# A change to a kernel

A Trainium2 kernel in raw Bass. Each change is traced through the code before it is run; then its result is given, and at the end why.

## The inputs

The reference program's inputs, by name, type and shape:

~~~text
x: float32 [4, 256, 256]
itok_BxS_13_99985: int32 [4, 256]
ctx_2048: float32 [4, 256, 256]
itok_BxS_0_1023: int32 [4, 256]
mask_BxSx4224_bf0: bool [4, 256, 528]
L0_ffn_gate_w: float32 [256, 768]
L0_ffn_up_w: float32 [256, 768]
L0_ffn_down_w: float32 [768, 256]
L0_ffn_gate_scale: float32 [768]
L0_ffn_up_scale: float32 [768]
L0_ffn_down_scale: float32 [256]
L1_ffn_w1: float32 [704, 256]
L1_ffn_w2: float32 [256, 704]
L1_ffn_w3: float32 [704, 256]
L2_xattn_wq: float32 [256, 256]
L2_xattn_wk: float32 [256, 256]
L2_xattn_wv: float32 [256, 256]
L2_xattn_wo: float32 [256, 256]
L2_ffn_gate_w: float32 [1024, 256]
L2_ffn_gate_b: float32 [1024]
L2_ffn_val_w: float32 [1024, 256]
L2_ffn_val_b: float32 [1024]
L2_ffn_out_w: float32 [256, 1024]
L2_ffn_out_b: float32 [256]
L3_xattn_W_kvc: float32 [256, 64]
L3_xattn_W_dq: float32 [256, 96]
L3_xattn_W_uq: float32 [96, 2048]
L3_xattn_W_qr: float32 [96, 1024]
L3_xattn_W_uk: float32 [64, 2048]
L3_xattn_W_kr: float32 [64, 64]
L3_xattn_W_uv: float32 [64, 2048]
L3_xattn_W_o: float32 [2048, 256]
L3_ffn_gate_w: float32 [256, 64]
L3_ffn_gate_proj_w: float32 [64, 256, 96]
L3_ffn_up_proj_w: float32 [64, 256, 96]
L3_ffn_down_proj_w: float32 [64, 96, 256]
~~~

## The kernel

This version passes the check below. Parts that the changes do not touch are left out, as marked.

~~~python
from contextlib import ExitStack
import numpy as np
import concourse.bass as bass
from concourse import mybir
F32 = mybir.dt.float32
F32R = mybir.dt.float32r
BF16 = mybir.dt.bfloat16
F16 = mybir.dt.float16
FP8 = mybir.dt.float8e4
I32 = mybir.dt.int32
U32 = mybir.dt.uint32
ALU = mybir.AluOpType
ACT = mybir.ActivationFunctionType
AX = mybir.AxisListType
P = 128
NT = 8
# ... lines 17 to 19 left out
HALF = 1536.0
MAGIC_HALF = MAGIC + 0x6600
FAR = -float(2.0 ** 100)
E7 = 64
CAP = 192
FIRST, LAST = 4, 62
ROW = D + 2 * E7
NONE = 8 * 1024
RSC = float(1.0 / np.sqrt(np.float32(32)))
SC4 = 1.0 / 16.0
SC6 = float(np.float32(1.0) / np.sqrt(np.float32(192)))
WN = (("w1", 1408, 704 * 256), ("w3", 1408, 704 * 256), ("w2", 1536, 704 * 256), ("g2", 2048, 1 << 18),
      ("v2", 2048, 1 << 18), ("o2", 2048, 1 << 18))
class Count:
    def __init__(self, sem, base):
        self.sem, self.base = sem, base
    def at(self, n):
        return self.sem, self.base + n
class Signals:
    def __init__(self, nc, ctx):
        self.nc, self.ctx = nc, ctx
        self.sems, self.value = {}, {}
    def __call__(self, name, n):
        if name not in self.sems:
            self.sems[name] = self.ctx.enter_context(self.nc.semaphore(name))
            self.value[name] = 0
        c = Count(self.sems[name], self.value[name])
        self.value[name] += n
        return c
class Mem:
    pass
class Room:
    def __init__(self, nc, at):
        self.nc, self.at = nc, at
    def __call__(self, name, shape, dt=F32):
        n = 1
        for d in shape[1:]:
            n *= d
        n *= {F32: 4, F32R: 4, I32: 4, U32: 4, BF16: 2, FP8: 1}[dt]
        t = self.nc.alloc_sbuf_tensor_at(name, shape, dt, offset=self.at)
        self.at += (n + 31) // 32 * 32
        assert self.at <= self.nc.sbuf_usable_end
        return t
def both(whole, low, a, e):
    whole.append(Room(a.nc, a.at)(f"w7f{e}", [P, 640]))
    low.append(a(f"w7l{e}", [P, 640], F32R))
NW, NX, NY = 12, 8, 4
def memory(nc, ctx, m):
    m.B = [ctx.enter_context(nc.psum_tensor(f"bank{i}", [P, 512], F32)) for i in range(8)]
    m.buf_in = nc.dram_tensor("slots_in", [E7 * CAP + 1024, ROW], F32, kind="Internal").ap()
    m.buf_out = nc.dram_tensor("rows_out", [NONE, D], F32, kind="Internal").ap()
    m.buf_bias = nc.dram_tensor("bias_parts", [3, 2048], BF16, kind="Internal").ap()
    a = Room(nc, (nc.sbuf_base + 31) // 32 * 32)
    m.X = a("X", [P, NT, D])
    hn = a.at
    m.HN = a("HN", [P, NT, D])
    m.ident, m.ones, m.before = [a(n, [P, P]) for n in ("ident", "ones", "before")]
    m.identb = a("identb", [P, P], BF16)
# ... lines 78 to 84 stand in the diff
    m.ids, m.seg = a("ids", [P, NT], I32), a("seg", [P, NT], I32)
    m.ge, m.em = a("ge", [P, 3, NT]), a("em", [P, 4, NT])
    m.HTh, m.HTl = [a("HT" + n, [P, 2, 1024], F32R) for n in "hl"]
    after_turned = a.at
    m.CTh, m.CTl = [a("CT" + n, [P, 4, 2, D], F32R) for n in "hl"]
    m.rsum = a("rsum", [P, 12])
    m.gw, m.rw = a("gw", [P, 6]), a("rw", [P, 6])
    m.bc = [a(f"bc{i}", [P, 2, 8]) for i in range(3)]
    m.bcp = a("bcp", [P, 3, 2, 8], BF16)
    ternary = a.at
    m.QW = {name: a("q_" + name, [P, cols], BF16) for name, cols, _ in WN}
    rest = a.at
    a = Room(nc, rest)
    m.CNh, m.CNl = [a("CN" + n, [P, NT, D], F32R) for n in "hl"]
    m.ax_at = (a.at, a.at + 8192)
    m.axh, m.axl = [a("x2" + n, [P, 4, 2 * D], F32R) for n in "hl"]
    second = a.at
    m.xraw = a("xraw", [P, 4, 2 * D])
    context = a.at
    m.CN = a("CN", [P, NT, D])
    m.CT = a("CT", [P, 4, 2, D])
    after_context = a.at
    m.w0 = a("w0", [P, 3, 1536], F32R)
    m.gs, m.us = a("gs", [P, 6]), a("us", [P, 6])
    m.dsb = a("dsb", [P, D])
    first = a.at
    a = Room(nc, first)
    m.w0raw = a("w0raw", [P, 3, 1536])
    m.w0q = a("w0q", [P, 3, 1536], FP8)
    m.sl = [a(f"sl{i}", [P, 512]) for i in range(2)]
    m.u0 = [a(f"u0{i}", [P, 2, 512]) for i in range(2)]
    m.u0h, m.u0l = [[a(f"u0{n}{i}", [P, 2, 512], F32R) for i in range(2)] for n in "hl"]
    a = Room(nc, first)
    m.sg0 = [a(f"sg{i}", [P, 512]) for i in range(2)]
    m.hf = [a(f"hf{i}", [P, 512]) for i in range(3)]
    m.hh, m.hl = [a("h" + n, [P, 9, 512], F32R) for n in "hl"]
    m.tmp = [a(f"tmp{i}", [P, D]) for i in range(2)]
    a = Room(nc, after_context)
    m.nm2 = [a(f"nm2{i}", [P, 2]) for i in range(6)]
    m.p2 = [a(f"p2{i}", [P, 2, 256]) for i in range(6)]
    m.hnsh, m.hnsl = [[a(f"hns{n}{i}", [P, D], F32R) for i in range(3)] for n in "hl"]
    over = Room(nc, context)
    m.pt2 = [over(f"pt2{i}", [P, 2, 256]) for i in range(4)] + [a(f"pt2{i}", [P, 2, 256]) for i in range(4, 8)]
    m.at2 = [a(f"at2{i}", [P, 256]) for i in range(2)]
    m.su2, m.ri2 = [[a(f"{n}2{i}", [P, 2, 4]) for i in range(2)] for n in ("su", "ri")]
    raws = a.at
    m.raw = [a(f"raw{i}", [P, 2048]) for i in range(3)]
    factors = second + 77952 + 4096 + 1024 + 512
    a = Room(nc, raws)
    m.f1 = ffn_memory(a, a, a, a, "l1f", 704, False)
    a = Room(nc, second)
    m.qth, m.qtl = [a("qt" + n, [P, 2, 1024], F32R) for n in "hl"]
    m.kth, m.ktl = [a("kt" + n, [P, 2, 1024], F32R) for n in "hl"]
    m.vnh, m.vnl = [a("vn" + n, [P, NT, D], F32R) for n in "hl"]
    m.p4 = [a(f"p4{i}", [P, 512]) for i in range(2)]
    m.pt4h, m.pt4l = [[a(f"pt4{n}{i}", [P, 4, 256], F32R) for i in range(2)] for n in "hl"]
    m.ot4h, m.ot4l = [[a(f"ot4{n}{i}", [P, 2, 256], F32R) for i in range(2)] for n in "hl"]
    m.nm4, m.bi4, m.su4, m.ri4 = [a(n, [P, NT]) for n in ("nm4", "bi4", "su4", "ri4")]
# ... lines 143 to 166 left out
    a.at = al.at
# ... lines 168 to 203 left out
    m.hT32 = Room(nc, hn)("hT32", [P, 2, 1024])
    m.row7 = a("row7", [P, NT, ROW])
    m.wt7 = m.row7[:, :, D:D + E7]
    m.rg = a("rg", [P, 2, 64])
    m.base7 = a("base7", [1, 128])
    m.lo7 = a("lo7", [P, NT, 64])
    m.mk7 = a("mk7", [P, NT * 64], BF16)
    m.oneb, m.beforeb = a("oneb", [P, P], BF16), a("beforeb", [P, P], BF16)
    m.sl7 = a("sl7", [P, NT, 64])
    m.m87, m.s87 = [a(n, [P, NT, 8]) for n in ("m87", "s87")]
    m.si7 = a("si7", [P, NT, 8], U32)
    m.ng7, m.sm7, m.r7 = [a(n, [P, NT]) for n in ("ng7", "sm7", "r7")]
    m.top7, m.fit7 = a("top7", [1, 1]), a("fit7", [1, 1], I32)
    assert a.at <= rest
    a = Room(nc, sixth)
    m.w7h.append(a("w7h3", [P, 640], F32R))
    both(m.w7f, m.w7l, a, 3)
    assert a.at <= seventh
    a = Room(nc, top)
    m.ex7, m.mr7 = a("ex7", [P, NT, 64]), a("mr7", [P, NT, 64])
    a = Room(nc, rest)
    for e in range(NW):
        m.w7h.append(a(f"w7h{FIRST + e}", [P, 640], F32R))
        both(m.w7f, m.w7l, a, FIRST + e)
    m.sg7 = [a(f"sg7{i}", [96, 512]) for i in range(3)]
    m.h7 = [a(f"h7{i}", [96, 512]) for i in range(3)]
    m.h7h, m.h7l = [[a(f"h7{n}{i}", [96, 512], F32R) for i in range(3)] for n in "hl"]
    assert a.at == rest + NW * 5120 + 12 * 2048
    m.xe7 = [a(f"xe7{i}", [96, 2, ROW]) for i in range(NX)]
    m.x7h, m.x7l = [[a(f"x7{n}{i}", [P, 2, CAP], F32R) for i in range(3)] for n in "hl"]
    m.ye7 = [a(f"ye7{i}", [96, 2, D]) for i in range(NY)]
    m.wv7 = a("wv7", [96, LAST - FIRST, 2])
    m.di7 = a("di7", [96, LAST - FIRST, 2], U32)
    assert a.at <= seventh
    a = Room(nc, rest)
    m.rw7 = [a(f"rw7{i}", [P, 8, D]) for i in range(6)]
    assert a.at <= rest + 10 * 5120
    a = Room(nc, rest + NW * 5120 + 18 * 2048)
    m.rw7 += [a(f"rw7{i}", [P, 8, D]) for i in range(6, NT)]
    assert a.at <= seventh
def ffn_memory(a, ax, ag, al, tag, hid, bias):
    f = Mem()
    nh, nk = hid // 2, (hid + 127) // 128
    f.mx, f.mc, f.rc, f.dg, f.du = [al(f"{tag}x{i}", [P, NT]) for i in range(5)]
    f.hmx, f.hmc, f.hrc, f.dh = [al(f"{tag}y{i}", [P, NT]) for i in range(4)]
    f.xf = [ax(f"{tag}xf{i}", [P, D]) for i in range(3)]
    f.xqt = [ax(f"{tag}xqt{i}", [P, 2, P], BF16) for i in range(2)]
    f.sg = [ag(f"{tag}sg{i}", [P, nh]) for i in range(2)]
    f.h = [a(f"{tag}h{i}", [P, hid]) for i in range(3)]
    f.hqt = [a(f"{tag}hqt{i}", [P, nk, P], BF16) for i in range(2)]
    if bias:
        f.r1, f.r2 = [al(f"{tag}r{i}", [P, NT]) for i in range(2)]
        f.r9 = al(f"{tag}r9", [P, NT, 9], BF16)
    return f
def mm3(T, out, lh, ll, rh, rl, first, last, **kw):
    T.matmul(out, lh, rh, start=first, stop=False, **kw)
    T.matmul(out, lh, rl, start=False, stop=False, **kw)
    return T.matmul(out, ll, rh, start=False, stop=last, **kw)
# ... lines 262 to 272 stand in the diff
        V, m = self.nc.vector, self.m
        V.wait_ge(*x)
        V.bn_stats(m.st[:, t, :], m.X[:, t, :]).then_inc(self.bn.sem, 1)
        V.wait_ge(*self.bn.at(t + 1))
        V.bn_aggr(m.mv[:, t, :], m.st[:, t, :]).then_inc(self.mv.sem, 1)
    def vector_var(self, g):
        V, m = self.nc.vector, self.m
        p = slice(2 * g, 2 * g + 2)
        V.wait_ge(*self.mv.at(2 * g + 2))
        V.tensor_scalar(m.ve[:, p], m.mv[:, p, 1], EPS, self.width, ALU.add, ALU.mult).then_inc(self.var.sem, 1)
    def gpsimd_rstd(self, g):
        G, m = self.nc.gpsimd, self.m
        p = slice(2 * g, 2 * g + 2)
        G.wait_ge(*self.var.at(g + 1))
        G.tensor_tensor(m.rs[:, p], m.ve[:, p], m.neghalf[:], ALU.pow).then_inc(self.rstd.sem, 1)
    def vector_apply(self, g):
        V, m = self.nc.vector, self.m
        V.wait_ge(*self.rstd.at(g + 1))
# ... lines 291 to 296 stand in the diff
        if g >= 2:
            T.wait_ge(*self.htl.at(g - 1))
        for c in range(2):
            for j in range(2):
                i = T.transpose(m.B[g % 2][:, c * 256 + j * 128:c * 256 + j * 128 + 128],
                                m.HN[:, 2 * g + j, c * 128:c * 128 + 128], m.ident[:])
        i.then_inc(self.tr.sem, 1)
    def scalar_high(self, g):
        A, m = self.nc.scalar, self.m
        A.wait_ge(*self.tr.at(g + 1))
        A.copy(m.HTh[:, :, 256 * g:256 * g + 256],
               m.B[g % 2][:].rearrange("p (c n) -> p c n", c=2)).then_inc(self.hth.sem, 1)
    def vector_low(self, g):
        V, m = self.nc.vector, self.m
        w = slice(256 * g, 256 * g + 256)
        V.wait_ge(*self.hth.at(g + 1))
        V.tensor_tensor(m.HTl[:, :, w], m.B[g % 2][:].rearrange("p (c n) -> p c n", c=2),
                        m.HTh[:, :, w].bitcast(F32), ALU.subtract).then_inc(self.htl.sem, 1)
    def vector(self, missing, x):
        for g in range(6):
            if g < 4:
                for t in (2 * g, 2 * g + 1):
                    if t >= missing:
                        self.vector_stats(t, x(t))
                self.vector_var(g)
            if 1 <= g < 5:
                self.vector_apply(g - 1)
            if g >= 2:
                self.vector_low(g - 2)
    def vector_rest(self, x):
        self.vector_stats(7, x(7))
        self.vector_var(3)
        self.vector_low(2)
        self.vector_apply(3)
    def gpsimd(self):
        for g in range(4):
            self.gpsimd_rstd(g)
    def tensor(self):
        for g in range(4):
            self.tensor_turn(g)
    def scalar(self):
        for g in range(4):
            self.scalar_high(g)
def begin(nc, io, m, sig):
    m.const = sig("consts", 10)
    m.ld_x = [sig(f"load{g}", 16) for g in range(4)]
    m.ld_ctxT, m.ld_ids, m.ld_ctx, m.ld_seg = [sig(f"load{i}", 16) for i in range(4, 8)]
    m.ld_w0 = [sig(f"load{k}", 16) for k in range(8, 11)]
    m.ld_scale = sig("load11", 48)
    m.zeroed = sig("slots_zeroed", 16 * 8)
    def sync():
        S = nc.sync
        for g in range(4):
            S.dma_start(m.X[:, 2 * g:2 * g + 2, :], io["x"][:, 2 * g:2 * g + 2, :]).then_inc(m.ld_x[g].sem, 16)
        S.dma_start(m.CT[:], io["ctxT"]).then_inc(m.ld_ctxT.sem, 16)
        S.dma_start(m.ids[:], io["ids"]).then_inc(m.ld_ids.sem, 16)
        S.dma_start(m.CN[:], io["ctx"]).then_inc(m.ld_ctx.sem, 16)
        S.dma_start(m.seg[:], io["seg"]).then_inc(m.ld_seg.sem, 16)
# ... lines 355 to 365 left out
        G, c = nc.gpsimd, m.const
        G.memset(m.ident[:], 0.0).then_inc(c.sem, 1)
        G.wait_ge(*c.at(1))
        G.affine_select(out=m.ident[:], in_=m.ident[:], compare_op=ALU.not_equal, fill=1.0, base=0,
                        pattern=[[-1, P]], channel_multiplier=1).then_inc(c.sem, 1)
# ... lines 371 to 377 left out
        G.affine_select(out=m.before[:], in_=m.ones[:], compare_op=ALU.is_ge, fill=0.0, base=-1,
                        pattern=[[1, P]], channel_multiplier=-1).then_inc(c.sem, 1)
# ... lines 380 to 382 left out
def l0x(nc, io, m, sig):
    T, V, A, G, B = nc.tensor, nc.vector, nc.scalar, nc.gpsimd, m.B
    norm = m.norm = Norm(nc, m, sig)
    x = m.x = sig("x", 32)
    done = m.xfinal = lambda t: x.at(16 * (t // 4) + 12 + t % 4 + 1)
    nxt = m.next_norm = Norm(nc, m, sig)
# ... lines 389 to 441 left out
    def vector_masks():
        V.wait_ge(*m.ld_ids.at(16))
        V.tensor_copy(m.idf[:], m.ids[:]).then_inc(em.sem, 1)
        V.wait_ge(*em.at(1))
        for k in range(3):
            V.tensor_scalar(m.ge[:, k, :], m.idf[:], 3125.0 * (k + 1), None, ALU.is_ge).then_inc(em.sem, 1)
        V.wait_ge(*em.at(4))
        V.tensor_scalar(m.em[:, 0, :], m.ge[:, 0, :], -1.0, 1.0, ALU.mult, ALU.add).then_inc(em.sem, 1)
# ... lines 450 to 452 left out
    def vector_add(k):
# ... lines 454 to 456 left out
        for j in range(2):
            b = (0, 1, 6, 7)[(2 * k + j) % 4]
            V.wait_ge(*down.at(2 * k + j + 1))
            for i2 in range(2):
# ... lines 461 to 463 left out
                V.scalar_tensor_tensor(m.X[:, t, :], B[b][:, i2 * 256:i2 * 256 + 256], m.em[:, e, t:t + 1],
                                       m.X[:, t, :], ALU.mult, ALU.add).then_inc(x.sem, 1)
    def vector():
# ... lines 467 to 471 left out
        for k in range(9):
            if k == 5:
                for t in range(4):
                    nxt.vector_stats(t, done(t))
            if k < 8:
                for f in range(2):
                    V.wait_ge(*gate.at(2 * k + f + 1))
                    V.tensor_tensor(m.u0[k % 2][:, f, :], B[bank(k, f)][:], m.sl[f][:],
                                    ALU.mult).then_inc(hid.sem, 1)
# ... lines 481 to 493 left out
def l0f(nc, io, m, sig):
    T, V, A, G, B = nc.tensor, nc.vector, nc.scalar, nc.gpsimd, m.B
    norm, prev = m.next_norm, m.xfinal
# ... lines 497 to 499 left out
    m.next_norm = Norm(nc, m, sig, False, width=32.0)
# ... lines 501 to 556 left out
    def vector_add(n):
        for j in range(2):
            b = 6 + j
            V.wait_ge(*down.at(2 * n + j + 1))
            for i2 in range(2):
# ... lines 562 to 564 left out
                V.tensor_tensor(m.tmp[i2][:], B[b][:, i2 * 256:i2 * 256 + 256], m.dsb[:],
                                ALU.mult).then_inc(scaled.sem, 1)
                V.wait_ge(*scaled.at(t + 1))
                V.tensor_tensor(m.X[:, t, :], m.X[:, t, :], m.tmp[i2][:], ALU.add).then_inc(x.sem, 1)
    def vector():
        norm.vector(4, prev)
        V.wait_ge(*m.ld_scale.at(48))
        for k in range(14):
            if k < 12:
# ... lines 574 to 576 left out
                V.scalar_tensor_tensor(m.hf[k % 3][:], B[3 + 2 * (k % 2)][:], m.us[:, k % 6:k % 6 + 1],
                                       m.sg0[k % 2][:], ALU.mult, ALU.mult).then_inc(hid.sem, 1)
# ... lines 579 to 591 left out
def l1x(nc, io, m, sig):
    T, V, A, G, S, B = nc.tensor, nc.vector, nc.scalar, nc.gpsimd, nc.sync, m.B
    norm, prev = m.next_norm, m.xfinal
    x = m.x = sig("x", NT)
    done = m.xfinal = lambda t: x.at(t + 1)
    nxt = m.next_norm = Norm(nc, m, sig, False)
# ... lines 598 to 648 left out
    def vector_mean(k):
        V.wait_ge(*wsum.at(k + 1))
        V.tensor_scalar(m.gw[:, k:k + 1], B[7][:, 0:1], 1.0 / WN[k][2], EPS, ALU.mult,
# ... lines 652 to 654 left out
    def gpsimd_ternary(k, part):
        name, cols, _ = WN[k]
        r = m.raw[k % 3][:, 0:cols]
        if part == 0:
            G.wait_ge(*wrec.at(k + 1))
            G.tensor_scalar(r, r, m.rw[:, k:k + 1], MAGIC, ALU.mult, ALU.add).then_inc(wround.sem, 1)
            G.wait_ge(*wround.at(2 * k + 1))
            G.tensor_scalar(r, r, MAGIC + 1.0, MAGIC - 1.0, ALU.min, ALU.max).then_inc(wround.sem, 1)
        else:
            G.wait_ge(*wround.at(2 * k + 2))
            G.tensor_scalar(m.QW[name][:], r, -MAGIC, 1.0, ALU.add, ALU.mult).then_inc(m.wq.sem, 1)
# ... lines 666 to 728 left out
    def scalar():
        ffn = m.ahead[704]
        for k in range(20):
# ... lines 732 to 745 left out
            for t in split_tiles(k):
                A.wait_ge(*norm.hn.at(t + 1))
# ... lines 748 to 763 left out
    def vector():
# ... lines 765 to 768 left out
        norm.vector_apply(0)
# ... lines 770 to 773 left out
        for k in range(20):
            if k < 16:
                for odd in range(2):
                    V.wait_ge(*sc.at(2 * k + odd + 1))
                    V.tensor_reduce(m.nm2[2 * (k % 3) + odd][:], B[2 * (k % 2) + odd][:].rearrange(
                        "p (m n) -> p m n", m=2), AX.X, ALU.max, negate=True).then_inc(nm.sem, 1)
# ... lines 780 to 785 left out
                V.wait_ge(*ex.at(4 * t + 4))
                V.reciprocal(m.ri2[t % 2][:], m.su2[t % 2][:]).then_inc(ri.sem, 1)
            if k >= 5 and k % 2:
                t = k // 2 - 2
                if t >= 2:
                    V.wait_ge(*x.at(t - 1))
                V.wait_ge(*rb.at(t + 1))
                V.tensor_tensor(m.at2[t % 2][:], B[6][:, 0:256], m.rb2[t % 2][:], ALU.mult).then_inc(att.sem, 1)
            if k >= 6 and k % 2 == 0:
                nxt.vector_stats(k // 2 - 3, done(k // 2 - 3))
            if k in (9, 13, 17):
                nxt.vector_var((k - 9) // 4)
            if k in (15, 17, 19):
                g = (k - 15) // 2
                V.wait_ge(*hsl.at(2 * g + 2))
                nxt.vector_apply(g)
                if g == 0:
                    V.wait_ge(*m.wq.at(6))
                if g < 2:
                    ffn.vector_max_x(2 * g)
            if 1 <= k < 4:
                norm.vector_apply(k)
    def gpsimd_bias():
        for z in (m.b9, *m.f2.xr):
            G.memset(z[:], 0.0).then_inc(bzero.sem, 1)
        G.wait_ge(*m.biasld.at(48))
        for i in range(2):
            G.tensor_scalar(m.bc[0][:, i, :], m.bc[0][:, i, :], m.rw[:, 3 + i:4 + i], 1.0, ALU.mult,
                            ALU.mult).then_inc(bsplit.sem, 1)
        G.wait_ge(*bsplit.at(2))
        for i in range(3):
            G.tensor_copy(m.bcp[:, i], m.bc[i][:]).then_inc(bsplit.sem, 1)
            if i < 2:
                G.wait_ge(*bsplit.at(2 * i + 3))
                G.tensor_tensor(m.bc[i + 1][:], m.bc[i][:], m.bcp[:, i], ALU.subtract).then_inc(bsplit.sem, 1)
                G.wait_ge(*bsplit.at(2 * i + 4))
    def gpsimd():
        norm.gpsimd()
        for k in range(20):
            for t in split_tiles(k):
                G.wait_ge(*hsh.at(t + 1))
                G.tensor_tensor(m.hnsl[t % 3][:], m.HN[:, t, :], m.hnsh[t % 3][:].bitcast(F32),
                                ALU.subtract).then_inc(hsl.sem, 1)
            if k >= 5 and k % 2:
                t = k // 2 - 2
                G.wait_ge(*att.at(t + 1))
                G.tensor_tensor(m.X[:, t, :], m.at2[t % 2][:], m.X[:, t, :], ALU.add).then_inc(x.sem, 1)
            if 3 <= k < 15:
                gpsimd_ternary((k - 3) // 2, (k - 3) % 2)
            if k in (9, 13, 17):
                nxt.gpsimd_rstd((k - 9) // 4)
            if k in (16, 18):
                m.ahead[704].gpsimd_scales(k - 16)
        m.gpsimd_bias = gpsimd_bias
    return {"tensor": tensor, "scalar": scalar, "vector": vector, "gpsimd": gpsimd, "sync": sync}
def bitffn(nc, io, m, sig, f, hid, names, kidx, missing, bias, beside):
    T, V, A, G, S, B = nc.tensor, nc.vector, nc.scalar, nc.gpsimd, nc.sync, m.B
    nh, nk = hid // 2, (hid + 127) // 128
# ... lines 844 to 850 stand in the diff
    mx, mc, rc, dg, du = [sig(n, 4) for n in ("x_max", "x_clip", "x_recip", "x_gate_scale", "x_up_scale")]
    xq, xt, xqt, dm = [sig(n, NT) for n in ("x_quant", "x_quant_T", "x_quant_T_sbuf", "down")]
    hmx, hmc, hrc, dh, hq, ht, hqt = [sig(n, NT) for n in (
        "h_max", "h_clip", "h_recip", "h_scale", "h_quant", "h_quant_T", "h_quant_T_sbuf")]
    up, gate, hd = [sig(n, 2 * NT) for n in ("up", "gate", "hid_p" if bias else "hid")]
    if bias:
        parts9, xr, xb = sig("x_recip_parts", 20), sig("x_recip_T", NT), sig("x_biased", NT)
    ahead = m.ahead[hid] = Mem()
    def sync():
        S.wait_ge(*prev(NT - 1))
        beside["sync"]()
    def tensor_up(t, halves=(0, 1)):
        T.wait_ge(*xqt.at(t + 1))
        if t == 0:
            T.wait_ge(*m.wq.at(6))
        if bias:
            T.wait_ge(*xr.at(t + 1))
        for c2 in halves:
            bg, bu = 2 + 2 * c2, 3 + 2 * c2
            w = slice(c2 * nh, c2 * nh + nh)
            if t:
                T.wait_ge(*hd.at(2 * (t - 1) + c2 + 1))
            for i, (bank, wt) in enumerate(((bg, wg), (bu, wu))):
                T.matmul(B[bank][:, 0:nh], f.xqt[t % 2][:, 0, :], wt[:, 0, w], start=True, stop=False)
                r = T.matmul(B[bank][:, 0:nh], f.xqt[t % 2][:, 1, :], wt[:, 1, w], start=False, stop=not bias)
                if bias:
                    r = T.matmul(B[bank][:, 0:nh], f.xr[t % 2][:], m.b9[:, i * hid + w.start:i * hid + w.stop],
                                 start=False, stop=True)
            r.then_inc(up.sem, 1)
    def tensor_turn_x(t):
        T.wait_ge(*xq.at(t + 1))
        if t:
            T.wait_ge(*xqt.at(t))
        pb = B[0][:].bitcast(BF16)
        if bias:
            T.wait_ge(*parts9.at(t // 2 * 5 + 5))
            if t == 0:
                T.wait_ge(*m.biasrows.at(48))
            if t:
                T.wait_ge(*xr.at(t))
            T.transpose(pb[0:9, 256:384], f.r9[:, t, :], m.identb[:])
        xl = low_half(f.xf[t % 3][:], D)
        for c in range(2):
            i = T.transpose(pb[:, c * 128:c * 128 + 128], xl[:, c * 128:c * 128 + 128], m.identb[:])
        i.then_inc(xt.sem, 1)
    def tensor_turn_h(t):
        T.wait_ge(*hq.at(t + 1))
        if t:
            T.wait_ge(*hqt.at(t))
        pb, hl = B[6][:].bitcast(BF16), low_half(f.h[t % 3][:], hid)
        for c in range(nk):
            k = min(128, hid - 128 * c)
            i = T.transpose(pb[0:k, c * 128:c * 128 + 128], hl[:, c * 128:c * 128 + k], m.identb[:])
        i.then_inc(ht.sem, 1)
    def tensor_down(t):
        T.wait_ge(*hqt.at(t + 1))
        if t == 0 and bias:
# ... lines 908 to 914 left out
    def tensor():
        for k in range(3, NT + 5):
# ... lines 917 to 926 left out
            if k in (9, 11):
                if bias and k == 11:
                    T.wait_ge(*m.rows_done.at(1))
                nxt.tensor_turn((k - 9) // 2)
# ... lines 931 to 961 left out
    def scalar():
        for k in range(3, NT + 5):
# ... lines 964 to 969 left out
            if k < NT + 1:
                scalar_turned_x(k - 1)
            if k < NT:
                scalar_round_x(k)
            if 4 <= k < NT + 4:
                scalar_turned_h(k - 4)
            if k in (9, 11):
                nxt.scalar_high((k - 9) // 2)
    def vector_max_h(t):
        w = slice(t, t + 1)
        V.wait_ge(*hd.at(2 * t + 2))
        V.tensor_reduce(f.hmx[:, w], f.h[t % 3][:], AX.X, ALU.max, apply_absolute_value=True).then_inc(hmx.sem, 1)
        V.wait_ge(*hmx.at(t + 1))
        V.tensor_scalar(f.hmc[:, w], f.hmx[:, w], EPS, 1.0 / 127.0, ALU.max, ALU.mult).then_inc(hmc.sem, 1)
        V.wait_ge(*hmc.at(t + 1))
        V.reciprocal(f.hrc[:, w], f.hmc[:, w]).then_inc(hrc.sem, 1)
    def vector_up(t):
        if t % 2 == 0:
            V.wait_ge(*du.at(t // 2 + 1))
        if t >= 3:
            V.wait_ge(*ht.at(t - 2))
        for c2 in range(2):
            w = slice(c2 * nh, c2 * nh + nh)
            V.wait_ge(*gate.at(2 * t + c2 + 1))
            V.scalar_tensor_tensor(f.h[t % 3][:, w], B[3 + 2 * c2][:, 0:nh], f.du[:, t:t + 1], f.sg[c2][:], ALU.mult,
                                   ALU.mult).then_inc(hd.sem, 1)
    def vector_max_x(t):
        w, p = slice(t, t + 2), t // 2
        V.wait_ge(*norm.hn.at(t + 2))
        V.tensor_reduce(f.mx[:, w], m.HN[:, w, :], AX.X, ALU.max, apply_absolute_value=True).then_inc(mx.sem, 1)
        V.wait_ge(*mx.at(p + 1))
        V.tensor_scalar(f.mc[:, w], f.mx[:, w], EPS, 1.0 / 127.0, ALU.max, ALU.mult).then_inc(mc.sem, 1)
        V.wait_ge(*mc.at(p + 1))
        V.reciprocal(f.rc[:, w], f.mc[:, w]).then_inc(rc.sem, 1)
    def vector_add(t):
        V.wait_ge(*dm.at(t + 1))
        V.wait_ge(*dh.at(t + 1))
        if bias:
            V.wait_ge(*xb.at(t + 1))
        V.scalar_tensor_tensor(m.X[:, t, :], B[7][:, 0:D], f.dh[:, t:t + 1], m.X[:, t, :], ALU.mult,
                               ALU.add).then_inc(x.sem, 1)
    def vector():
        for t in range(missing, NT):
            norm.vector_stats(t, prev(t))
        norm.vector_var(3)
        vector_up(0)
        for k in range(3, NT + 5):
            if "vector" in beside:
                beside["vector"](k)
            if k < NT + 3:
                vector_max_h(k - 3)
            if k == 4:
                norm.vector_apply(3)
            if k < NT and k % 2 == 0:
                vector_max_x(k)
            if k >= 6:
                nxt.vector_stats(k - 6, done(k - 6))
            if k in (7, 9, 11):
# ... lines 1028 to 1035 stand in the diff
                vector_add(k - 5)
    def gpsimd_scales(t):
        w, p = slice(t, t + 2), t // 2
        G.wait_ge(*mc.at(p + 1))
        if t == 0:
            G.wait_ge(*m.wq.at(6))
        G.tensor_scalar(f.dg[:, w], f.mc[:, w], m.gw[:, kidx[0]:kidx[0] + 1], 1.0, ALU.mult, ALU.mult).then_inc(dg.sem, 1)
        G.tensor_scalar(f.du[:, w], f.mc[:, w], m.gw[:, kidx[1]:kidx[1] + 1], 1.0, ALU.mult, ALU.mult).then_inc(du.sem, 1)
        if bias:
            G.wait_ge(*rc.at(p + 1))
            for i, r in enumerate((f.rc, f.r1, f.r2)):
                G.tensor_copy(f.r9[:, w, 3 * i:3 * i + 3], r[:, w].unsqueeze(2).to_broadcast([P, 2, 3])).then_inc(
                    parts9.sem, 1)
                if i < 2:
                    G.wait_ge(*parts9.at(5 * p + 2 * i + 1))
                    G.tensor_tensor((f.r1, f.r2)[i][:, w], r[:, w], f.r9[:, w, 3 * i], ALU.subtract).then_inc(
                        parts9.sem, 1)
                    G.wait_ge(*parts9.at(5 * p + 2 * i + 2))
    def gpsimd_scale_h(t):
        w = slice(t, t + 1)
        G.wait_ge(*hmc.at(t + 1))
        G.tensor_scalar(f.dh[:, w], f.hmc[:, w], m.gw[:, kidx[2]:kidx[2] + 1], 1.0, ALU.mult, ALU.mult).then_inc(dh.sem, 1)
    def gpsimd_bias(t):
        G.tensor_tensor(m.X[:, t, :], m.X[:, t, :], m.bb[:], ALU.add).then_inc(xb.sem, 1)
    def gpsimd():
        norm.gpsimd_rstd(3)
        if bias:
            G.wait_ge(*m.biasld.at(48))
        for k in range(3, NT + 5):
            if k < NT and k % 2 == 0:
                gpsimd_scales(k)
            if k < NT + 3:
                gpsimd_scale_h(k - 3)
            if bias and k < NT + 3:
# ... lines 1070 to 1075 stand in the diff
    ahead.vector_max_x, ahead.gpsimd_scales = vector_max_x, gpsimd_scales
    parts = {"tensor": tensor, "scalar": scalar, "vector": vector, "gpsimd": gpsimd}
    if bias:
        parts["sync"] = sync
    return parts
def l2x(nc, io, m, sig):
    T, V, A, G, S, B = nc.tensor, nc.vector, nc.scalar, nc.gpsimd, nc.sync, m.B
    norm, prev = m.next_norm, m.xfinal
    x = m.x = sig("x", NT)
    done = m.xfinal = lambda t: x.at(t + 1)
    nxt = m.next_norm = Norm(nc, m, sig, False)
    pj, pjh, pjl = sig("qkv", 12), sig("qkv_hi", 12), sig("qkv_lo", 12)
    sc, nm, bi, ex, ri, tr = [sig(n, NT) for n in ("scores", "neg_max", "exp_bias", "exps", "recip", "probs_T")]
    pth, ptl = sig("probs_T_hi", NT), sig("probs_T_lo", NT)
    pv, oh, ol, y = [sig(n, 4) for n in ("heads", "heads_hi", "heads_lo", "heads_out")]
    def wx(a, i, c):
        return a[:, i, c * D:c * D + D]
    def tensor_project():
        i = 0
        for n in range(2):
            w = slice(n * 512, n * 512 + 512)
            T.wait_ge(*norm.htl.at(2 * n + 2))
            for part in range(2):
                for e in range(2):
                    if i == 2:
                        norm.tensor_turn(3)
                    b = 2 + i % 4
                    if i >= 4:
                        T.wait_ge(*pjl.at(i - 3))
                    for c in range(2):
                        r = mm3(T, B[b][:], wx(m.axh, part, c)[:, e * 128:e * 128 + 128],
                                wx(m.axl, part, c)[:, e * 128:e * 128 + 128], m.HTh[:, c, w], m.HTl[:, c, w],
                                c == 0, c == 1)
                    r.then_inc(pj.sem, 1)
                    i += 1
            for g in (2 * n, 2 * n + 1):
                b = 2 + i % 4
                if i >= 4:
                    T.wait_ge(*pjl.at(i - 3))
                for j in range(2):
                    t = 2 * g + j
                    for c in range(2):
                        r = mm3(T, B[b][:, j * 256:j * 256 + 256], m.HTh[:, c, t * 128:t * 128 + 128],
                                m.HTl[:, c, t * 128:t * 128 + 128], wx(m.axh, 2, c), wx(m.axl, 2, c), c == 0, c == 1)
                r.then_inc(pj.sem, 1)
                i += 1
    def projected():
        i = 0
        for n in range(2):
            w = slice(n * 512, n * 512 + 512)
            for dh, dl in ((m.qth, m.qtl), (m.kth, m.ktl)):
                for e in range(2):
                    yield i, B[2 + i % 4][:], dh[:, e, w], dl[:, e, w]
                    i += 1
            for g in (2 * n, 2 * n + 1):
                p = slice(2 * g, 2 * g + 2)
                yield i, B[2 + i % 4][:].rearrange("p (m n) -> p m n", m=2), m.vnh[:, p, :], m.vnl[:, p, :]
                i += 1
# ... lines 1134 to 1230 left out
    def vector():
# ... lines 1232 to 1238 left out
        for k in range(NT + 3):
            if k >= 5 and k % 2 == 1:
                for t in (k - 5, k - 4):
                    nxt.vector_stats(t, done(t))
                nxt.vector_var((k - 5) // 2)
            if k < NT:
                V.wait_ge(*sc.at(k + 1))
                V.tensor_reduce(m.nm4[:, k:k + 1], B[k % 2][:], AX.X, ALU.max, negate=True).then_inc(nm.sem, 1)
                V.wait_ge(*nm.at(k + 1))
                V.tensor_scalar(m.bi4[:, k:k + 1], m.nm4[:, k:k + 1], SC4, None, ALU.mult).then_inc(bi.sem, 1)
# ... lines 1249 to 1257 left out
            if k in (6, 8, 10):
                nxt.vector_apply(k // 2 - 3)
            if k in (7, 8):
                ffn.vector_max_x(2 * (k - 7))
            if k >= 3 and (k - 3) % 2 == 1:
# ... lines 1263 to 1268 left out
                for j in range(2):
                    t = 2 * g + j
                    V.scalar_tensor_tensor(m.X[:, t, :], B[6 + g % 2][:, j * 256:j * 256 + 256], m.ri4[:, t:t + 1],
                                           m.X[:, t, :], ALU.mult, ALU.add).then_inc(x.sem, 1)
    def gpsimd():
# ... lines 1274 to 1276 left out
        nxt.gpsimd_rstd(0)
        ffn.gpsimd_scales(0)
        nxt.gpsimd_rstd(1)
        ffn.gpsimd_scales(2)
        nxt.gpsimd_rstd(2)
    return {"tensor": tensor, "scalar": scalar, "vector": vector, "gpsimd": gpsimd}
def l2w(nc, io, m, sig):
    A, G = nc.scalar, nc.gpsimd
# ... lines 1285 to 1297 left out
def keys(nc, io, m, sig):
    T, V, A, G, S, B = nc.tensor, nc.vector, nc.scalar, nc.gpsimd, nc.sync, m.B
# ... lines 1300 to 1302 left out
    rope, turned, added, roph = [sig(n, c) for n, c in (
        ("rope_keys", 4), ("rope_turned", 4), ("rope_added", 2), ("rope_hi", 4))]
    m.keys_done = sig("keys", 4)
    unit, rows, m.rows_done = sig("ident_fp32r", 1), sig("value_rows", 1), sig("value_rows_sbuf", 1)
# ... lines 1307 to 1332 left out
    def tensor(k):
# ... lines 1334 to 1340 left out
        if 5 <= k < 9:
# ... lines 1342 to 1345 left out
            else:
                T.wait_ge(*turned.at(k - 5))
            mm3(T, B[1][:], m.krh[:, j, :], m.krl[:, j, :], m.KBh[low, half(n)], m.KBl[low, half(n)],
                True, True).then_inc(rope.sem, 1)
        if k == 9:
            T.wait_ge(*unit.at(1))
            T.wait_ge(*turned.at(4))
# ... lines 1353 to 1356 left out
            i.then_inc(rows.sem, 1)
    def scalar(k):
# ... lines 1359 to 1361 left out
        if 11 <= k < 13:
            for t in range(4 * k - 44, 4 * k - 40):
                A.activation(m.nm6[:, t, :], m.iota[:], ACT.Square,
                             bias=m.segf[:, t:t + 1]).then_inc(square.sem, 1)
# ... lines 1366 to 1374 left out
    def vector(k):
        if k == 3:
            V.wait_ge(*m.ld_seg.at(16))
            V.tensor_copy(m.segf[:], m.seg[:]).then_inc(seg.sem, 1)
            V.wait_ge(*seg.at(1))
            V.tensor_scalar(m.segf[:], m.segf[:], -1.0, 4.0, ALU.mult, ALU.add).then_inc(seg.sem, 1)
# ... lines 1381 to 1384 left out
        if 6 <= k < 10:
# ... lines 1386 to 1389 left out
            V.tensor_tensor(m.tk[2 * n + j][:].rearrange("p (a n) -> p a n", a=2),
                            B[1][:].rearrange("p (a n) -> p a n", a=2), (cosk2, sint2)[j], ALU.mult).then_inc(turned.sem, 1)
        if k == 10:
            V.wait_ge(*rows.at(1))
# ... lines 1394 to 1400 left out
    def vector_window():
        V.wait_ge(*square.at(8))
        V.tensor_scalar(m.nm6[:], m.nm6[:], 20.0, FAR, ALU.is_gt, ALU.mult).then_inc(m.window.sem, 1)
    m.vector_window = vector_window
    def gpsimd(k):
        if k == 4:
            G.tensor_copy(m.identr[:], m.ident[0:64, 0:64]).then_inc(unit.sem, 1)
        if k in (7, 9):
            n = (k - 7) // 2
            G.wait_ge(*turned.at(2 * n + 2))
            G.tensor_tensor(m.tk[2 * n][:], m.tk[2 * n][:], m.tk[2 * n + 1][:], ALU.add).then_inc(added.sem, 1)
    return {"tensor": tensor, "scalar": scalar, "vector": vector, "gpsimd": gpsimd, "sync": sync}
def l3p(nc, io, m, sig):
    T, V, A, G, B = nc.tensor, nc.vector, nc.scalar, nc.gpsimd, m.B
    norm, prev = m.next_norm, m.xfinal
# ... lines 1416 to 1509 left out
def l3x(nc, io, m, sig):
    T, V, A, G, B = nc.tensor, nc.vector, nc.scalar, nc.gpsimd, m.B
# ... lines 1512 to 1514 left out
    m.next_norm = Norm(nc, m, sig, rows=m.row7[:, :, 0:D])
# ... lines 1516 to 1664 left out
    def vector():
        V.wait_ge(*m.window.at(1))
        for k in range(74):
# ... lines 1668 to 1682 left out
            if 3 <= k < 67:
# ... lines 1684 to 1686 left out
                for s in range(2):
                    v = V.tensor_tensor_reduce(
                        out=m.sc6[k2 % 3][:, s, :], in0=B[2 + k2 % 2][:, s * 256:s * 256 + 256],
                        in1=m.nm6[:, 2 * g + k2 % 2, :], scale=-SC6, scalar=3.0e38, op0=ALU.add, op1=ALU.min,
                        accum_out=m.mn6[k2 % 5][:, s:s + 1])
                v.then_inc(mn.sem, 1)
            if k < 64 and k % 2 == 0:
                q, j = k // 2, k // 2 % 2
                V.wait_ge(*qp.at(q + 1))
                V.tensor_tensor(m.qs[j][:], B[1][:, 0:256], m.sint[:], ALU.mult).then_inc(qs.sem, 1)
                V.tensor_tensor(m.qf[j][:], B[0][:].rearrange("p (s n) -> p s n", s=2), m.cosa[:],
                                ALU.mult).then_inc(qf.sem, 1)
                V.wait_ge(*qf.at(q + 1))
                for s in range(2):
                    half = slice(64 * s, 64 * s + 64)
                    v = V.tensor_tensor(m.qf[j][half, s, :], m.qf[j][half, s, :], m.qs[j][half, :], ALU.add)
# ... lines 1703 to 1707 left out
            if k >= 26:
# ... lines 1709 to 1711 left out
                if ago == 2:
                    r.norm.vector_apply(g)
# ... lines 1714 to 1719 left out
            if k >= 10 and k % 2 and (k - 10) // 2 % 8 == 7:
                g = (k - 10) // 16
                V.wait_ge(*y.at(8 * g + 8))
                for q in range(2):
                    t = 2 * g + q
                    V.tensor_tensor(m.X[:, t, :], B[7][:, q * 256:q * 256 + 256], m.X[:, t, :],
                                    ALU.add).then_inc(x.sem, 1)
    def gpsimd():
        r.gpsimd_small()
        for k in range(74):
            if 4 <= k < 68:
                j = (k - 4) % 5
                G.wait_ge(*ri.at(k - 3))
                for s in range(2):
                    i = G.tensor_scalar(m.p6[j][:, s, :], m.p6[j][:, s, :], m.ri6[j][:, s:s + 1], 1.0, ALU.mult,
                                        ALU.mult)
# ... lines 1736 to 1747 left out
class Weights:
    def __init__(self, nc, io, m, sig):
        self.nc, self.io, self.m = nc, io, m
        self.ld = [sig(f"load{s}", 16 * (E7 // 8)) for s in range(8)]
        self.hi = sig("w7_hi", E7)
        self.lo_v, self.lo_g = sig("w7_lo_v", E7 - FIRST), sig("w7_lo_g", FIRST)
# ... lines 1754 to 1778 left out
        G = self.nc.gpsimd
# ... lines 1780 to 1782 left out
class Router:
    def __init__(self, nc, io, m, sig):
        self.nc, self.io, self.m = nc, io, m
        self.norm = m.next_norm
        self.rld, self.bld = sig("load10", 16), sig("load11", 16)
        self.small, self.ht32, self.lg, self.lo, self.m8, self.mr, self.mk = [sig(n, c) for n, c in (
            ("ones_bf16", 2), ("normed_T_f32", 4), ("logits", 4), ("logits_sbuf", 4), ("top8", 8), ("replaced", 8),
            ("chosen", 4))]
        self.cnt, self.sl, self.s8, self.si = [sig(n, c) for n, c in (
            ("counts", 4), ("slots", 4), ("slots8", 8), ("slot_ids", 4))]
        self.total, self.top, m.fit = sig("totals", 1), sig("largest", 1), sig("fit", 1)
        m.scattered = sig("scattered", 16 * 64)
        self.ng, self.ex, self.wt = sig("neg_top", 4), sig("exps_router", 8), sig("router_weights", 20)
        self.places = sig("places", 8)
# ... lines 1797 to 1801 left out
        G, m = self.nc.gpsimd, self.m
# ... lines 1803 to 1808 left out
    def tensor_turn(self, g, bank):
        T, m = self.nc.tensor, self.m
        T.wait_ge(*self.norm.hn.at(2 * g + 2))
# ... lines 1812 to 1843 left out
    def vector_mask(self, g, bank):
# ... lines 1845 to 1856 left out
        V.tensor_scalar(m.ng7[:, p], m.m87[:, p, 0], -1.0, None, ALU.mult).then_inc(self.ng.sem, 1)
    def vector_places(self, g):
        V, m = self.nc.vector, self.m
        V.wait_ge(*self.mk.at(g + 1))
        for t in (2 * g, 2 * g + 1):
            V.tensor_tensor_scan(m.row7[:, t, D + E7:ROW], m.ones[:, 0:E7], m.mk7[:, t * 64:t * 64 + 64],
                                 m.place[:, t:t + 1], ALU.mult, ALU.add).then_inc(self.places.sem, 1)
# ... lines 1864 to 1883 left out
    def vector_slots(self, g, bank):
        V, m, p = self.nc.vector, self.m, slice(2 * g, 2 * g + 2)
        V.wait_ge(*self.cnt.at(g + 1))
        V.tensor_tensor(m.sl7[:, p, :].rearrange("p m n -> p (m n)"), bank[:, 0:128],
                        m.mk7[:, 128 * g:128 * g + 128], ALU.mult).then_inc(self.sl.sem, 1)
# ... lines 1889 to 1892 left out
        V.tensor_scalar(m.si7[:, p, :], m.s87[:, p, :], -1.0, None, ALU.add).then_inc(self.si.sem, 1)
    def gpsimd_scatter(self, g, i):
        G, m = self.nc.gpsimd, self.m
# ... lines 1896 to 1902 left out
        G.indirect_dma_start(out=m.buf_in, out_offset=bass.IndirectOffsetOnAxis(ap=m.si7[:, t, j:j + 1], axis=0),
                             in_=m.row7[:, t, :], in_offset=None).then_inc(m.scattered.sem, 16)
# ... lines 1905 to 1909 left out
    def vector_weights(self, g):
        V, m, p = self.nc.vector, self.m, slice(2 * g, 2 * g + 2)
        V.wait_ge(*self.ex.at(2 * g + 2))
        V.tensor_tensor(m.wt7[:, p, :], m.ex7[:, p, :],
                        m.mk7[:, 128 * g:128 * g + 128].rearrange("p (m n) -> p m n", m=2),
                        ALU.mult).then_inc(self.wt.sem, 1)
        V.wait_ge(*self.wt.at(5 * g + 1))
        V.reduce_sum(m.sm7[:, p], m.wt7[:, p, :], AX.X).then_inc(self.wt.sem, 1)
# ... lines 1918 to 1920 left out
        for t in (2 * g, 2 * g + 1):
            V.tensor_scalar(m.wt7[:, t, :], m.wt7[:, t, :], m.r7[:, t:t + 1], None, ALU.mult).then_inc(self.wt.sem, 1)
    def vector_fit(self, bank):
        V, m = self.nc.vector, self.m
        V.wait_ge(*self.total.at(1))
        V.reduce_max(m.top7[:], bank[0:1, 0:64], AX.X).then_inc(self.top.sem, 1)
        V.wait_ge(*self.top.at(1))
        V.tensor_scalar(m.fit7[:], m.top7[:], float(CAP), None, ALU.is_le).then_inc(m.fit.sem, 1)
class Dense:
    def __init__(self, nc, m, sig, runs, others=0):
        self.nc, self.m = nc, m
        self.up, self.gate, self.hid, self.hidh, self.hidl = [sig(n, runs + others) for n in (
            "up", "gate", "hid", "hid_hi", "hid_lo")]
        self.down = sig("down", 2 * runs + others)
# ... lines 1935 to 1938 left out
    def tensor_up(self, i, e, n, part, at=None):
# ... lines 1940 to 1956 left out
    def vector(self, i, at):
        V, m, n = self.nc.vector, self.m, i % 2
        V.wait_ge(*self.gate.at(at + 1))
        V.tensor_tensor(m.h7[n][:], m.B[self.up_banks(i)[1]][0:96, :], m.sg7[n][:], ALU.mult).then_inc(self.hid.sem, 1)
# ... lines 1961 to 1974 left out
    def vector_add(self, i, e, n, downs, x, before):
        V, m = self.nc.vector, self.m
        for j in range(2):
            V.wait_ge(*self.down.at(downs + j + 1))
            for i2 in range(2):
# ... lines 1980 to 1982 left out
                V.scalar_tensor_tensor(m.X[:, t, :], m.B[self.down_bank(i, j)][:, i2 * 256:i2 * 256 + 256],
                                       m.wt7[:, t, e:e + 1], m.X[:, t, :], ALU.mult, ALU.add).then_inc(x.sem, 1)
def head(nc, io, m, sig):
    T, V, A, G, S, B = nc.tensor, nc.vector, nc.scalar, nc.gpsimd, nc.sync, m.B
    r, w7, prev, norm = m.router, m.weights, m.xfinal, m.next_norm
# ... lines 1988 to 2036 left out
    def vector():
        r.vector_stats(3, prev)
        r.norm.vector_apply(3)
# ... lines 2040 to 2067 left out
def few(nc, io, m, sig):
    T, V, A, G, S, B = nc.tensor, nc.vector, nc.scalar, nc.gpsimd, nc.sync, m.B
# ... lines 2070 to 2086 left out
    def rows(buf, e):
# ... lines 2088 to 2091 left out
    def sync():
        S.wait_ge(*m.scattered.at(16 * 64))
        for k in range(ns + 2):
            if k < ns:
# ... lines 2096 to 2098 left out
                S.dma_start(m.xe7[k % NX][:], rows(m.buf_in, FIRST + k)).then_inc(xld[k % NX].sem, 16)
# ... lines 2100 to 2108 left out
        for t in range(NT):
            S.wait_ge(*(xs.at(rank(t) + 1) if t in by_tensor else x.at(4 * nl + rank(t) + 1)))
            S.dma_start(io["out"][:, t, :], m.X[:, t, :]).then_inc(out.sem, 16)
# ... lines 2112 to 2167 left out
    def tensor_sum(t):
# ... lines 2169 to 2174 left out
        T.matmul(B[6][:, 0:D], m.ident[:], m.X[:, t, :], start=False, stop=True).then_inc(summed.sem, 1)
# ... lines 2176 to 2195 left out
    def scalar():
# ... lines 2197 to 2210 left out
        for t in by_tensor:
            A.wait_ge(*summed.at(rank(t) + 1))
            A.copy(m.X[:, t, :], B[6][:, 0:D]).then_inc(xs.sem, 1)
# ... lines 2214 to 2226 left out
    def vector_gated(s):
        n, w = part(s)
        V.wait_ge(*gate.at(s + 1))
        V.tensor_tensor(m.h7[n][:, w], B[2 + s % 2][0:96, CAP:2 * CAP], m.sg7[s % 3][:, 0:CAP],
                        ALU.mult).then_inc(hid.sem, 1)
    def vector_sum(t):
        r, n = m.rw7[t], 3 * rank(t)
        V.wait_ge(*rld[t].at(16))
        V.tensor_tensor(r[:, 0:4, :], r[:, 0:4, :], r[:, 4:8, :], ALU.add).then_inc(red.sem, 1)
        V.wait_ge(*red.at(n + 1))
        V.tensor_tensor(r[:, 0:2, :], r[:, 0:2, :], r[:, 2:4, :], ALU.add).then_inc(red.sem, 1)
        V.wait_ge(*red.at(n + 2))
        V.tensor_tensor(r[:, 0, :], r[:, 0, :], r[:, 1, :], ALU.add).then_inc(red.sem, 1)
    def vector():
# ... lines 2241 to 2259 left out
        for t in range(NT):
# ... lines 2261 to 2265 left out
            V.tensor_tensor(m.X[:, t, :], m.X[:, t, :], m.rw7[t][:, 0, :], ALU.add).then_inc(x.sem, 1)
# ... lines 2267 to 2276 left out
def every(nc, io, m, sig):
    T, V, A, G, S = nc.tensor, nc.vector, nc.scalar, nc.gpsimd, nc.sync
# ... lines 2279 to 2282 left out
    def sync():
# ... lines 2284 to 2287 left out
        for t in range(NT):
            S.wait_ge(*x.at(4 * (runs - 2 + t // 4) + t % 4 + 1))
            S.dma_start(io["out"][:, t, :], m.X[:, t, :]).then_inc(out.sem, 16)
# ... lines 2291 to 2321 left out
    m, sig = Mem(), Signals(nc, ctx)
# ... lines 2323 to 2340 left out
    sig.value = {name: value.get(name, 0) for name in sig.sems}
# ... lines 2342 to 2355 left out
def layouts(i):
    a = {k: np.asarray(v) for k, v in i.items()}
    def rows(m, n=None):
# ... lines 2359 to 2367 left out
    z["w0"] = np.stack([rows(a["L0_ffn_gate_w"]), rows(a["L0_ffn_up_w"]), rows(a["L0_ffn_down_w"])], 1)
# ... lines 2369 to 2371 left out
    z["w1"] = rows(a["L1_ffn_w1"].T)
    z["w3"] = rows(a["L1_ffn_w3"].T)
    z["w2"] = rows(np.concatenate([a["L1_ffn_w2"].T, np.zeros((64, D), np.float32)], 0))
    z["w4"] = np.stack([rows(a["L2_xattn_" + n].T) for n in ("wq", "wk", "wv", "wo")], 1)
    z["g2"] = rows(a["L2_ffn_gate_w"].T)
    z["v2"] = rows(a["L2_ffn_val_w"].T)
    z["o2"] = rows(a["L2_ffn_out_w"].T)
# ... lines 2379 to 2400 left out
def kernel(**inputs):
# ... lines 2402 to 2405 left out
    for name, v in layouts(inputs).items():
        arrays[f"in_{name}"] = v
        io[name] = nc.dram_tensor(f"in_{name}", v.shape, mybir.dt.from_np(v.dtype), kind="ExternalInput").ap()
    io["out"] = nc.dram_tensor("out_0", (P, NT, D), F32, kind="ExternalOutput").ap()
# ... lines 2410 to 2413 left out
~~~

## The check

Each version is built for the chip and then run in the instruction-level simulator with its race detector on. The run must end, and the outputs must be finite and agree with the reference within bounds. A version can fail by a data race, a semaphore race, a deadlock, NaN or inf, wrong values, a read of memory that it has not written, or a refusal by the build. The simulator fills memory that was never written with NaN and refuses most reads of bytes that still belong to an earlier tile.

## Change 1, to the kernel above

~~~diff
--- before.py
+++ after.py
@@ -78,7 +78,7 @@
     m.neghalf = a("neghalf", [P, 2])
     m.st = a("st", [P, NT, 6])
     m.mv = a("mv", [P, NT, 2])
-    m.ve, m.rs, m.idf, m.segf = [a(n, [P, NT]) for n in ("ve", "rs", "idf", "segf")]
+    m.ve, m.rs, m.sh, m.idf, m.segf = [a(n, [P, NT]) for n in ("ve", "rs", "sh", "idf", "segf")]
     m.zt = a("zt", [P, ROW])
     m.place = a("place", [P, NT])
     m.placei = a("placei", [P, NT], I32)
@@ -262,11 +262,11 @@
 def low_half(a, n):
     return a.bitcast(BF16).rearrange("p (n two) -> p n two", two=2)[:, 0:n, 0]
 class Norm:
-    def __init__(self, nc, m, sig, turned=True, rows=None, width=1.0):
+    def __init__(self, nc, m, sig, turned=True, rows=None, width=1.0, shifted=0):
         self.nc, self.m, self.width = nc, m, width
         self.rows = m.HN if rows is None else rows
         self.bn, self.mv, self.hn = sig("bn", NT), sig("meanvar", NT), sig("normed", NT)
-        self.var, self.rstd = sig("var", 4), sig("rstd", 4)
+        self.var, self.rstd, self.shift = sig("var", 4), sig("rstd", 4), sig("shift", shifted)
         if turned:
             self.tr, self.hth, self.htl = sig("normed_T", 4), sig("normed_T_hi", 4), sig("normed_T_lo", 4)
     def vector_stats(self, t, x):
@@ -291,6 +291,16 @@
         for t in (2 * g, 2 * g + 1):
             V.tensor_scalar(self.rows[:, t, :], m.X[:, t, :], m.mv[:, t, 0:1], m.rs[:, t:t + 1],
                             ALU.subtract, ALU.mult).then_inc(self.hn.sem, 1)
+    def gpsimd_apply(self, g):
+        G, m = self.nc.gpsimd, self.m
+        for t in (2 * g, 2 * g + 1):
+            G.wait_ge(*self.rstd.at(g + 1))
+            G.tensor_scalar(m.sh[:, t:t + 1], m.mv[:, t, 0:1], m.rs[:, t:t + 1], -1.0, ALU.mult,
+                            ALU.mult).then_inc(self.shift.sem, 1)
+        for t in (2 * g, 2 * g + 1):
+            G.wait_ge(*self.shift.at(t + 1))
+            G.tensor_scalar(self.rows[:, t, :], m.X[:, t, :], m.rs[:, t:t + 1], m.sh[:, t:t + 1], ALU.mult,
+                            ALU.add).then_inc(self.hn.sem, 1)
     def tensor_turn(self, g):
         T, m = self.nc.tensor, self.m
         T.wait_ge(*self.hn.at(2 * g + 2))
@@ -844,7 +854,7 @@
     norm, prev = m.next_norm, m.xfinal
     x = m.x_of[hid] = sig("x", NT)
     done = m.xfinal = lambda t: x.at(t + 1)
-    nxt = m.next_norm = Norm(nc, m, sig)
+    nxt = m.next_norm = Norm(nc, m, sig, shifted=6)
     wg = m.QW[names[0]][:].rearrange("p (c m) -> p c m", c=2)
     wu = m.QW[names[1]][:].rearrange("p (c m) -> p c m", c=2)
     wd = m.QW[names[2]][:].rearrange("p (c m) -> p c m", m=D)
@@ -1028,8 +1038,6 @@
                 nxt.vector_var((k - 7) // 2)
             if k in (10, 12):
                 nxt.vector_low((k - 10) // 2)
-            if k in (8, 10, 12):
-                nxt.vector_apply((k - 8) // 2)
             if k < NT + 2:
                 vector_up(k - 2)
             if k >= 5:
@@ -1070,6 +1078,7 @@
                 gpsimd_bias(k - 3)
             if k in (7, 9, 11):
                 nxt.gpsimd_rstd((k - 7) // 2)
+                nxt.gpsimd_apply((k - 7) // 2)
             beside["gpsimd"](k)
     ahead.tensor_turn_x, ahead.tensor_up = tensor_turn_x, tensor_up
     ahead.scalar_round_x, ahead.scalar_turned_x, ahead.scalar_gate = scalar_round_x, scalar_turned_x, scalar_gate
~~~

### Trace

1. Hunks in order.
   - `memory`: adds `m.sh`, [P, 8] F32, 32 bytes, between `rs` and `idf`. Everything placed above it moves up by 32 bytes.
   - `Norm.__init__`: adds parameter `shifted=0` and semaphore `shift` with that many counts.
   - `Norm.gpsimd_apply(g)`: new. It reads `mv`, `rs`, `X`, `sh`; writes `sh` and `rows`; increments `shift` and `hn`.
   - `bitffn`: `nxt = Norm(..., shifted=6)`.
   - `bitffn.vector`: removes `nxt.vector_apply` at k = 8, 10, 12.
   - `bitffn.gpsimd`: adds `nxt.gpsimd_apply` at k = 7, 9, 11, after `gpsimd_rstd`.

2. Space. With D = 256 and NT = 8, the bytes up to `HTl` are:
   - X and HN 16384, three [P, P] 1536, identb 256, neghalf 32, st 192, mv 64, four small ones 128
   - zt 1536, place and placei 64, ids and seg 64, ge 96, em 128, HT 16384
   - `after_turned` = 36864

   CT adds 16384, rsum 64, gw and rw 64, bc 192, bcp 96, and QW 20992, so `rest` = 74656 above the base. The expert layout ends at `rest` + 61440 + 24576 + 24576 + 9216 + 8192 + 960 = 203616. The first layer ends at `second` + 95808 = 203232. Each becomes 32 larger. About 208 KiB is usable, so by these two sums alone the base can take about 9 KB. `sixth`, `seventh` and `top` are defined in left-out lines; that part of the layout cannot be summed. Rooms relative to `rest` move together, and 32 keeps the 32-byte rounding.

3. Counts of `shift`. Only `bitffn` passes 6; the others call `sig("shift", 0)`, which leaves the value alone. At g = 0 the increments bring it to 1 and 2, and the waits are `shift.at(1)` and `at(2)`. At g = 1 they bring it to 3 and 4, with waits 3 and 4. At g = 2 they are 5 and 6. The second `bitffn` has base 6 and repeats this to 12. No count is short. All increments come from GpSimd, in one queue. One more semaphore is used; the total in use is not fully printed, so the limit cannot be checked exactly.

4. Operands of the new instructions. `G.tensor_scalar(m.sh[:, t:t+1], m.mv[:, t, 0:1], m.rs[:, t:t+1], -1.0, ...)` takes a pointer scalar and an immediate. The second takes two [P, 1] scalars, both fp32. Everything is in SBUF; GpSimd touches no PSUM here. The algebra is X·rs + (−mean·rs), equal to (X − mean)·rs. In `tensor_scalar` the first op uses `m.rs` with mult and the second `m.sh` with add, so the order is right. The difference is fp32 rounding only. `EPS` and `width=1.0` are already inside `rs`.

5. RAW on GpSimd. Is `rs` landed when `sh` is computed? `G.wait_ge(*self.rstd.at(g + 1))` precedes the first read, on the producer's own increment. Is `sh` landed? `shift.at(t + 1)` precedes each read. The Trainium skill's GPSIMD page warns that consecutive Pool instructions are no barrier between the Q7 cores and that a semaphore wait is needed where another core's partitions are read. Here each core reads its own partitions, and a wait is there as well.

6. RAW from Vector. `mv` and `X` were formerly read on Vector. For g = 0, `vector_stats(1, done(1))` waits for x of tile 1, does `bn_stats`, then `bn_aggr` increments `mv`. `vector_var(0)` waits `mv.at(2)` and increments `var`. `gpsimd_rstd(0)` waits `var.at(1)`. So both statistics and the final X of tiles 0 and 1 are ordered before GpSimd reads them. For g = 1 and 2 the counts are mv 4 and 6, var 2 and 3.

7. WAR on `HN`. GpSimd now overwrites tiles 2g and 2g+1 while this FFN uses HN as input. Could ScalarE still be quantising tile 1 at g = 0? The chain is `var` ← `done(1)` ← `vector_add(1)`, which waits `dm.at(2)`. The down product waits `hqt`, which follows `hq`. That quantisation needs the `h` made from `gate` and `up`. `tensor_up(1)` waits `xqt.at(2)`, and `tensor_turn_x(1)` waits `xq.at(2)`. That quantisation is the read of HN, so it is ordered. `vector_max_x` is earlier on Vector and made the scale factors in the same chain. The same chain serves g = 2 with tiles 4 and 5. Tiles 6 and 7 are not touched by `gpsimd_apply`.

8. WAR on `X`, `mv`, `rs`, `sh`. The next writer of X[:, 0] is in the next layer, for example the last `scalar_tensor_tensor` of `l2x`. It depends on the transposes, which wait `hn.at(2g + 2)`, now incremented by the GpSimd reads themselves. The next `bn_aggr` into `mv` waits for that layer's x, and its `rstd` waits on the resulting `var`. The second FFN's write of `sh` stands behind the same chain. Within this FFN, `vector_add(7)` or `gpsimd_bias(7)` writes other tiles: at k = 7 `gpsimd_bias(4)` and apply of 0, 1; at k = 9 bias(6) and apply of 2, 3.

9. Can different increments meet a wait on `hn`? There are now two producers: GpSimd for counts 1..6 and Vector for 7 and 8 through `norm.vector_apply(3)` in the next layer. The old norm's eight come first: Vector waits `norm.hn.at(8)` in `vector_max_x(6)` at k = 6, before the `var` at k = 7 that lets GpSimd on. On the far side, `vector_apply(3)` waits `rstd.at(4)`, which comes from `gpsimd_rstd(3)`, behind `gpsimd_apply(2)` in the GpSimd queue. The skill's GPSIMD page says each core starts N+1 only after its share of N, and completion needs all eight cores, so `rstd` 4 comes after `hn` 6. The printed `gpsimd_rstd(3)` is in `bitffn`; that of `l2x` is in left-out lines. Since `rstd` has only GpSimd increments, it must follow the third one there too.

10. Removed block. `vector_apply` carried Vector's wait on `rstd` and put hn 2 after all Vector work up to k = 8; now it follows `var` at k = 7. What did TensorE gain from the later point? `nxt.tensor_turn(0)` writes bank 0, last read by the ScalarE copies of the turned x, counted by `xqt` and, with bias, by `xr`, which `tensor_up(7)` waits for. `tensor_turn(1)` writes bank 1, which `keys` uses: its Vector reads into `m.tk` are counted by `turned`, and at k = 11 `T.wait_ge(*m.rows_done.at(1))` covers the copy out of it. Neither rests on `hn`. In the printed code Vector's later `vector_low(0)` waits `hth.at(1)`, which comes after `tr`, after `hn`. The remaining bodies of `tensor` and `keys` are left out.

11. Cycles. At k = 7 GpSimd runs `gpsimd_scale_h(4)`, bias, `rstd(0)`, then apply. The only new waits are on `rstd` and `shift` of its own earlier instructions, so no new edge goes to another engine. Vector at k = 7 needs x of tile 1, added at k = 6, and `dh` 2 from an earlier trip. At k = 11 GpSimd waits var 3, which needs x of tile 5, added at k = 10 with `dh.at(6)` from GpSimd k = 8. TensorE's turn at k = 9 needs hn 2, from GpSimd k = 7. It closes.

12. Weighing. The riskiest new access is the GpSimd write of `HN` while ScalarE and Vector read the FFN input. `T.wait_ge(*xq.at(t + 1))`, through x and `var`, closes it. Next is the two-engine `hn` semaphore, closed by `rstd.at(4)` and the queue order. The numeric difference is rounding only. Residual risk lies in the unseen upper layout and in how strictly the detector treats `hn`. The forecast is a pass.

Verdict before the run: it passes the check (chance of passing: 86 in 100).

### Result

The version passed the check. It also gave the right result on a Trainium2 chip.

## Why change 1 passed

A near version deadlocked:

~~~text
DeadlockException: Deadlock detected!
simulate(): machine quiescent with 38 timeline(s) still parked — deadlock:
  core 0 I-2665: parked on SemWait { wait: SyncWait { sync_type: semaphore, id: 116, ant_name: Some("normed"), wait_mode: sem_ge_imm, wait_value: Some(34), wait_reg: None }, receive_overhead_ns: 29 }
  core 0 I-450: parked on SemWait { wait: SyncWait { sync_type: semaphore, id: 156, ant_name: Some("bias_split"), wait_mode: sem_ge_imm, wait_value: Some(7), wait_reg: None }, receive_overhead_ns: 0 }
[cut]
~~~

From that version to this one:

~~~diff
--- before.py
+++ after.py
@@ -263,9 +263,9 @@
     return a.bitcast(BF16).rearrange("p (n two) -> p n two", two=2)[:, 0:n, 0]
 class Norm:
-    def __init__(self, nc, m, sig, turned=True, rows=None, width=1.0):
+    def __init__(self, nc, m, sig, turned=True, rows=None, width=1.0, shifted=0):
         self.nc, self.m, self.width = nc, m, width
         self.rows = m.HN if rows is None else rows
         self.bn, self.mv, self.hn = sig("bn", NT), sig("meanvar", NT), sig("normed", NT)
-        self.var, self.rstd, self.shift = sig("var", 4), sig("rstd", 4), sig("shift", NT)
+        self.var, self.rstd, self.shift = sig("var", 4), sig("rstd", 4), sig("shift", shifted)
         if turned:
             self.tr, self.hth, self.htl = sig("normed_T", 4), sig("normed_T_hi", 4), sig("normed_T_lo", 4)
@@ -855,5 +855,5 @@
     x = m.x_of[hid] = sig("x", NT)
     done = m.xfinal = lambda t: x.at(t + 1)
-    nxt = m.next_norm = Norm(nc, m, sig)
+    nxt = m.next_norm = Norm(nc, m, sig, shifted=6)
     wg = m.QW[names[0]][:].rearrange("p (c m) -> p c m", c=2)
     wu = m.QW[names[1]][:].rearrange("p (c m) -> p c m", c=2)
~~~

The easiest place to break was the new `G.wait_ge(*self.shift.at(t + 1))`. The rule comes from the code. `Signals.__call__` adds `n` to the base of every later count of the same name, so each reservation that a later count builds on must equal the increments made.

Only `gpsimd_apply` increments `shift`: two per call, at k = 7, 9, 11, so six per `bitffn`. `sig("shift", shifted)` reserves 0 for other norms and 6 for these. The bases are 0 and 6, and the last waits are for 6 and 12.

The near version reserved `NT`, 8, in every `Norm`. `l0x` makes two norms, and `l0f` and `l1x` one each, so the first `bitffn` norm started at 32. GpSimd would wait for 33 while its own two increments bring the count to 2 at most.

The message fits. `normed` is parked at 34, which is 32 + 2: `hn.at(2)` of that norm, likely `tensor_turn(0)`. `bias_split` at 7 is the full total of `gpsimd_bias`, likely not reached because GpSimd stood still. The `shift` wait itself is not in the shown part of the message, so that link is likely.

The moved write of `HN` is ordered too: `T.wait_ge(*xq.at(t + 1))`, through the FFN result, `mv` and `var`, precedes `rstd`.

The trace in hindsight. The forecast was right. Step 3 decided it: 0 reserved by other norms, 6 by each `bitffn`, waits 1 to 6 and then 7 to 12, all met. Steps 7 and 9 closed the early overwrite of `HN` and the two producers of `hn`. 

Steps 2, 9 and 10 left parts open on unprinted lines: the layout up to `seventh`, `gpsimd_rstd(3)` of `l2x`, and the bodies of `tensor` and `keys`. The passing check settles for this build that the layout fits, that the semaphores suffice, and that the detector accepts `hn` incremented by two engines. The chip run gave the right result; it does not by itself prove the ordering.

To carry over. When a helper class reserves counts on a named semaphore shared by all its instances, recount for every instance the reservation against the increments really made, since an unused reservation raises the base of every later wait.
